# A change to a kernel

A Trainium2 kernel in raw Bass. Each change is traced through the code before it is run; then its result is given, and at the end why.

## The inputs

The reference program's inputs, by name, type and shape:

~~~text
L0_attn_a_x: float32 [16, 256, 128]
L0_attn_a_w_in: float32 [384, 128]
L0_attn_a_b_in: float32 [384]
L0_attn_a_w_out: float32 [128, 128]
L0_attn_a_b_out: float32 [128]
L0_attn_b_W_x: float32 [128, 96]
L0_attn_b_W_dt: float32 [64, 128]
L0_attn_b_b_dt: float32 [128]
L0_attn_b_A_log: float32 [128, 16]
L0_attn_b_D: float32 [128]
L0_attn_b_W_out: float32 [128, 128]
L0_attn_b_b_out: float32 [128]
L0_ffn_gate_w: float32 [128, 8]
L0_ffn_w1: float32 [8, 128, 512]
L0_ffn_w2: float32 [8, 512, 128]
~~~

## The kernel

This version passes the check below. Parts that the changes do not touch are left out, as marked.

~~~python
from contextlib import ExitStack
import concourse.bass as bass
from concourse import mybir
P = 128
F32 = mybir.dt.float32
F32R = mybir.dt.float32r
U32 = mybir.dt.uint32
I32 = mybir.dt.int32
ALU = mybir.AluOpType
ACT = mybir.ActivationFunctionType
AX = mybir.AxisListType
LN_EPS = 1e-5
SCAN_EPS = 1e-12
class Progress:
    def __init__(self, sem, events):
        self.sem, self.events, self.told = sem, events, 0
    def at(self, event, b):
        return self.sem, b * len(self.events) + (self.events.index(event) + 1)
    def done(self, event):
        assert self.events[self.told % len(self.events)] == event, (event, self.events[self.told % len(self.events)])
        self.told += 1
        return self.sem, 1
class Runs:
    def __init__(self, sem, events):
        self.sem, self.events, self.told = sem, events, 0
        self.flat = [(r, e) for r, names in enumerate(events) for e in names]
    def at(self, event, r):
        return self.sem, self.flat.index((r, event)) + 1
    def done(self, event, r):
        assert self.flat[self.told] == (r, event), (self.flat[self.told], r, event)
        self.told += 1
        return self.sem, 1
class Parts:
    def __init__(self, *parts):
        self.parts = parts
    def of(self, event):
        return next(p for p in self.parts if event in p.events)
    def at(self, event, b):
        return self.of(event).at(event, b)
    def done(self, event):
        return self.of(event).done(event)
def moe_hybrid_kernel(nc, x, wqkT, wvT, b_qk, b_v, woT, b_o, W_x, W_dt, b_dt, A_logT, D_skip, W_out, b_out2,
                      gate_w, w1, w2, out):
    NSEQ, L, D = x.shape
    T = L // P
    H = 16
    DH = D // H
    E, _, FF = w1.shape
    FC = FF // P
    R = W_dt.shape[0]
    N = A_logT.shape[0] // D
    SCALE = float(DH) ** -0.5
    assert D == P and T == 2 and FC == 4 and E == 8 and N == 16
# ... lines 54 to 60 stand in the diff
    def slots_of(ly, g):
        return GROUPS[ly][g] * T * K
    def blocks_of(ly, g):
        return (slots_of(ly, g) * P - E) // P + E
    def late(b):
        return b >= LATE
    def last_of_group(ly, b):
        g, q = group_of[ly][b]
        return q == GROUPS[ly][g] - 1
    RUNS = [(1, 0), (1, 1), (1, 2), (1, 3), (2, 0), (2, 1), (2, 2), (2, 3), (2, 4)]
    NBS = [blocks_of(*run) for run in RUNS]
    FIRST = [sum(NBS[:r]) for r in range(len(RUNS))]
    NSLOTS = [slots_of(*run) for run in RUNS]
# ... lines 74 to 79 stand in the diff
    CONSTS = 6 + 2 * E + NB + 1 + 2 * len(SEGS) + 3
    HG = 4
    LOW_COPY = (2, 1)
    CHUNKS = T * N * D // 512
    x_v = x.rearrange("b (c p) d -> b p c d", p=P)
    out_v = out.rearrange("b (c p) d -> b p c d", p=P)
    ctx = ExitStack()
    with ctx:
        def sb(name, shape, dt=F32):
            return ctx.enter_context(nc.sbuf_tensor(name, shape, dt))
        def bank(name):
            return ctx.enter_context(nc.psum_tensor(name, [P, 512], F32))
        def sem(name):
            return ctx.enter_context(nc.semaphore(name))
        ident = sb("ident", [P, P])
        upto = sb("upto", [P, P])
        seg = {n: sb(f"seg{n}", [P, E, n]) for n in SEGS}
        thr = sb("thr", [P, E])
        iotab = sb("iotab", [P, NB])
        after = sb("after", [P, P])
        ones = sb("ones", [P, P])
        iota8 = sb("iota8", [P, E])
        tick = sb("tick", [P, 3])
        copy_rows = sb("copy_rows", [P, 4])
        ln_eps = sb("ln_eps", [P, 1])
        scan_eps = sb("scan_eps", [P, 1])
        wqk_s = sb("wqk_s", [P, HG, 2, P])
# ... lines 107 to 120 left out
        X = sb("X", [P, NSEQ, T, P])
# ... lines 122 to 155 left out
        p_lv = sb("p_lv", [P, T])
        p_rs = sb("p_rs", [P, T])
        xnT = {1: sb("p_xnT", [P, L]), 2: sb("q_xnT", [P, L])}
        q_st = sb("q_st", [P, T, 6])
        q_mv = sb("q_mv", [P, T, 2])
        q_lv = sb("q_lv", [P, T])
        q_rs = sb("q_rs", [P, T])
        xnb, top, topi, eb, gbuf, pos, tw = ({} for _ in range(7))
        for ly in (1, 2):
            xnb[ly] = sb(f"xnb{ly}", [P, 2, GT[ly], P])
            top[ly] = sb(f"top{ly}", [P, GT[ly], 8])
            topi[ly] = sb(f"topi{ly}", [P, GT[ly], 8], U32)
            eb[ly] = sb(f"eb{ly}", [P, len(GROUPS[ly]), NB], I32)
            gbuf[ly] = sb(f"gbuf{ly}", [P, 2, T, K, P])
            pos[ly] = sb(f"pos{ly}", [P, len(GROUPS[ly]), GT[ly] * K], U32)
            tw[ly] = sb(f"tw{ly}", [P, len(GROUPS[ly]), GT[ly], K])
        tdiff = sb("tdiff", [P, GTM, K])
        texp = sb("texp", [P, GTM, K])
        tsum = sb("tsum", [P, GTM])
        trec = sb("trec", [P, GTM])
        hot_b = sb("hot", [P, E * GTM * K])
        inc_b = sb("inc", [P, E * GTM * K])
        rk_b = sb("rk", [P, E * GTM * K])
        gt = sb("gt", [P, E, E])
        nb = sb("nb", [P, E])
        iend = sb("iend", [P, E])
        ist = sb("ist", [P, E])
# ... lines 183 to 197 stand in the diff
        ma = bank("mix_bank")
        mp = bank("prep_bank")
        w_attn, w_scan, w_gate = (sem(f"w_{n}") for n in ("attn", "scan", "gate"))
        w_cat = sem("w_cat")
        w_ring = [sem(f"w_ring{n}") for n in range(WR)]
# ... lines 203 to 210 stand in the diff
        rounds = range(ROUNDS)
        GROUP_HALVES = range(1, 1 + HG)
        V_HALF = 5
        GATHER_HALVES = range(10, 14)
        ROUND_HALF = 3
        def round_of(half, later=0):
            return half - ROUND_HALF - later
        def round_bank(b, r):
            return r % 4 if b < SCAN_FIRST else r % 2
        attn_dve = Parts(Progress(sem("attn_ln_dve"), ["st0", "stats0", "stats1", "xn0", "xn"]),
                         Progress(sem("attn_qk_dve"), [f"qk{g}" for g in range(HG)] + ["v"]),
                         Progress(sem("attn_max_dve"), [f"max{r}" for r in rounds]),
                         Progress(sem("attn_sum_dve"), ["rz", "attsum", "o"]),
                         Progress(sem("attn_out_dve"), ["x1"]))
        attn_act = Parts(Progress(sem("attn_ln_act"), ["ln", "rstd"]),
                         Progress(sem("attn_qk_act"), ["xnT"] + [f"qk{g}" for g in range(HG)]),
                         Progress(sem("attn_exp_act"), [f"exp{r}" for r in rounds]),
                         Progress(sem("attn_out_act"), ["oT"]))
        attn_pe = Parts(Progress(sem("attn_qk_pe"), ["xnT"] + [f"qk{g}" for g in range(HG)] + ["v"]),
                        Progress(sem("attn_score_pe"), [f"score{r}" for r in rounds]),
                        Progress(sem("attn_out_pe"), ["oT", "out"]))
        attn_pool = Progress(sem("attn_pool"), ["xb"])
        chunks = range(CHUNKS)
        scan_dve = Parts(Progress(sem("scan_dve"), ["st0", "stats0", "stats1", "u0", "u", "dpre", "dneg", "delta", "du"]),
                         Progress(sem("scan_in_dve"), [f"P{k}" for k in chunks]),
                         Progress(sem("scan_out_dve"), [f"X{k}" for k in chunks]),
                         Progress(sem("scan_add_dve"), ["x3"]))
# ... lines 238 to 242 left out
                        Progress(sem("scan_sum_pe"), [f"S{k}" for k in chunks]),
                        Progress(sem("scan_out_pe"), ["yT", "out"]))
        late_pe = Progress(sem("late_pe"), [f"Y{k}" for k in chunks] + ["out"])
        late_act = Progress(sem("late_act"), ["yT"])
        scan_pool = Parts(Progress(sem("scan_pool"), ["uD", "xb"]),
                          Progress(sem("scan_arg_pool"), [f"arg{k}" for k in chunks]),
                          Progress(sem("scan_add_pool"), ["add1", "add2", "add3", "half0", "y0", "add5", "add6", "add7", "half1", "y1", "yD"]))
        ROUTE = ["diff", "hot", "sum", "rec", "w", "inc", "gt", "nb", "iend", "ist", "a1", "a2", "a3", "a4", "posf", "pos", "le", "cnt", "eb"]
        prep_dve, prep_act, prep_pe, route_dve, route_act, route_pe, comb_dve = ({} for _ in range(7))
        for ly in (1, 2):
            prep_dve[ly] = Parts(Progress(sem(f"prep{ly}_dve"), ["st0", "stats0", "stats1", "xn0", "xn"]),
                                 Progress(sem(f"prep{ly}_top_dve"), ["top0", "top1", "topi"]))
            prep_act[ly] = Parts(Progress(sem(f"prep{ly}_act"), ["ln", "rstd"]), Progress(sem(f"prep{ly}_xnT_act"), ["xnT"]))
            prep_pe[ly] = Progress(sem(f"prep{ly}_pe"), ["xnT", "lg"])
            route_dve[ly] = Progress(sem(f"route{ly}_dve"), ROUTE)
            route_act[ly] = Progress(sem(f"route{ly}_act"), ["texp"])
            route_pe[ly] = Progress(sem(f"route{ly}_pe"), ["cnt"])
            comb_dve[ly] = Progress(sem(f"comb{ly}_dve"), ["k0", "x"])
        def pair(r, j):
            return range(max(2 * j, 0), min(2 * j + 2, NBS[r]))
        PAIRS = [-(-n // 2) for n in NBS]
        run_pe = Runs(sem("run_pe"), [[e for j in range(PAIRS[r] + 1) for e in [f"dn{b}" for b in pair(r, j - 1)]
                                       + [f"T{b}" for b in pair(r, j)] + [f"up{b}" for b in pair(r, j)]] for r in range(len(RUNS))])
        run_act = Runs(sem("run_act"), [[f"h{b}" for b in range(n)] for n in NBS])
        run_dve = Runs(sem("run_dve"), [[e for j in range(PAIRS[r] + 1) for e in [f"o{b}" for b in pair(r, j - 1)]
                                         + [f"xT{b}" for b in pair(r, j)]] for r in range(len(RUNS))])
        def block_at(n):
# ... lines 270 to 293 stand in the diff
        def routed(n):
            return [(ly, group_of[ly][b][0]) for ly, b in [(1, tail_a.get(n))] + [(2, b) for b, _ in prepared(n)]
                    if b is not None and last_of_group(ly, b)]
        def last_prepared(n):
            return (prepared(n) or [(None, 0)])[-1][0]
        def run_events(n, half):
            events = []
            for r, run in enumerate(RUNS):
                p, h, halves = RUN_FIRST[run]
                k = (n - p) * HALVES + half - h
                steps = 2 * PAIRS[r] + 1
                events += [(r, s // 2, s % 2) for s in range(steps) if s * (halves - 1) // (steps - 1) == k]
            return events
        def turns(n, half):
            return [(r, j) for r, j, up in run_events(n, half) if not up]
        def ups(n, half):
            return [(r, j) for r, j, up in run_events(n, half) if up]
        assert all(len(run_events(n, half)) <= 1 for n in range(PHASES) for half in range(HALVES))
        def scatter_of(n):
            return routed(n - 1)
        def has(b):
            return not isinstance(b, int) or 0 <= b < NSEQ
        def wait_latest(eng, *uses):
            for progress, event, b in uses:
                if has(b):
                    eng.wait_ge(*progress.at(event, b))
                    return
        def run(phase):
            for n in range(PHASES):
                phase(n)
        bank_users = [[(b, r) for b in range(NSEQ) for r in rounds if round_bank(b, r) == n] for n in range(4)]
        def user_before(b, r):
            users = bank_users[round_bank(b, r)]
            i = users.index((b, r))
            return users[i - 1] if i else None
        def qk_bank(g):
            return (ma, mp)[g % 2]
        def by_expert(t, ly, g):
            return t[:, 0:E * slots_of(ly, g)].rearrange("p (e j) -> p e j", e=E)
        def exp_slot(k):
            return rings[:, k % SLOTS]
        def rec_slot(k):
            return rings[:, SLOTS + k]
        def quarter(k):
            return k // 4, slice((k % 4) * 512, (k % 4 + 1) * 512), range((k % 4) * 4, (k % 4) * 4 + 4)
        block = ctx.enter_context(nc.Block())
        @block.sync
        def _(sp):
            def load_block_weights(r, b):
                ly = RUNS[r][0]
                n = FIRST[r] + b
                if n >= WR:
                    before, at = block_at(n - WR)
                    sp.wait_ge(*run_pe.at(f"dn{at}", before))
                e = sp.value_load(eb[ly][0:1, RUNS[r][1], b:b + 1], min_val=0, max_val=E - 1)
                sp.dma_start(wring[:, n % WR].rearrange("p a f -> p (a f)"),
# ... lines 350 to 360 stand in the diff
                n = min(4, NBS[r] - 4 * j)
                sp.dma_start(yg[ly, g].rearrange("(b p) d -> p b d", p=P)[:, 4 * j:4 * j + n],
                             eos[:, j % 2, 0:n * P].rearrange("p (b d) -> p b d", d=P)).then_inc(s_yg[j % 2], 16)
            sp.dma_start(X[:, 0], x_v[0]).then_inc(s_xin[0], 16)
            for dst, src in ((wqk_s, wqkT), (wv_s, wvT), (bqk_s, b_qk), (wo_s, woT)):
                sp.dma_start(dst[:], src).then_inc(w_attn, 16)
            for dst, src in ((bv_s, b_v), (bo_s, b_o)):
                sp.dma_start(dst[:], src.partition_broadcast(P)).then_inc(w_attn, 16)
            sp.dma_start(gate_s[:], gate_w).then_inc(w_gate, 16)
            for b in range(1, NSEQ):
                sp.dma_start(X[:, b], x_v[b]).then_inc(s_xin[b], 16)
            for e in range(E):
                sp.dma_start(wcat[e][:, 0:FF], w1[e]).then_inc(w_cat, 16)
# ... lines 374 to 394 stand in the diff
        @block.gpsimd
        def _(pool):
            for dst, src in ((wx_s, W_x), (wdt_s, W_dt), (wout_s, W_out)):
                pool.dma_start(dst[:], src).then_inc(w_scan, 16)
            for dst, src in ((bdt_s, b_dt), (Abc, A_logT), (D_s, D_skip), (bout_s, b_out2)):
                pool.dma_start(dst[:], src.partition_broadcast(P)).then_inc(w_scan, 16)
            pool.memset(ident[:], 0.0).then_inc(c_pool, 1)
            pool.memset(upto[:], 1.0).then_inc(c_pool, 1)
            pool.memset(after[:], 1.0).then_inc(c_pool, 1)
            pool.memset(ones[:], 1.0).then_inc(c_pool, 1)
            for e in range(E):
                pool.memset(iota8[:, e:e + 1], float(e)).then_inc(c_pool, 1)
                pool.memset(thr[:, e:e + 1], float(P * e)).then_inc(c_pool, 1)
            for b in range(NB):
                pool.memset(iotab[:, b:b + 1], float(b)).then_inc(c_pool, 1)
            for n in SEGS:
                pool.memset(seg[n][:, :, 0:1], 0.0).then_inc(c_pool, 1)
                pool.memset(seg[n][:, :, 1:], 1.0).then_inc(c_pool, 1)
            pool.memset(stage[:], 0.0).then_inc(c_pool, 1)
            pool.memset(ln_eps[:], LN_EPS).then_inc(c_pool, 1)
            pool.memset(scan_eps[:], SCAN_EPS).then_inc(c_pool, 1)
            pool.wait_ge(c_pool, CONSTS - 3)
            pool.affine_select(out=ident[:], in_=ident[:], compare_op=ALU.not_equal, fill=1.0, base=0,
                               pattern=[[-1, P]], channel_multiplier=1).then_inc(c_pool, 1)
            pool.affine_select(out=upto[:], in_=upto[:], compare_op=ALU.is_ge, fill=0.0, base=0,
                               pattern=[[1, P]], channel_multiplier=-1).then_inc(c_pool, 1)
            pool.affine_select(out=after[:], in_=after[:], compare_op=ALU.is_gt, fill=0.0, base=0,
# ... lines 422 to 448 left out
                    pool.tensor_tensor(ysum[:], rec_slot(k - 1), rec_slot(k), ALU.add).then_inc(*scan_pool.done(f"add{k}"))
                    return
                pool.wait_ge(*scan_pool.at(f"add{k - 1}", b))
                pool.tensor_tensor(ysum[:], ysum[:], rec_slot(k), ALU.add).then_inc(*scan_pool.done(f"add{k}"))
                if k % 4 == 3:
                    pool.wait_ge(*scan_pool.at(f"add{k}", b))
                    pool.tensor_tensor(ysum[:, 0:2 * D], ysum[:, 0:2 * D], ysum[:, 2 * D:4 * D],
                                       ALU.add).then_inc(*scan_pool.done(f"half{c}"))
                    pool.wait_ge(*scan_pool.at(f"half{c}", b))
                    wait_latest(pool, (scan_pe, "yT", b - 2))
                    pool.tensor_tensor(y_b[:, b % 2, c], ysum[:, 0:D], ysum[:, D:2 * D], ALU.add).then_inc(*scan_pool.done(f"y{c}"))
            def scan_rest(b):
                pool.wait_ge(*scan_dve.at("u", b))
                if late(b - 2):
                    pool.wait_ge(*late_pe.at("Y7", b - 2 - LATE))
                else:
                    wait_latest(pool, (scan_pool, "yD", b - 2))
                pool.tensor_tensor(uD_b[:, b % 2], u_s[:], D_s[:].unsqueeze(1).broadcast_to([P, T, P]),
                                   ALU.mult).then_inc(*scan_pool.done("uD"))
                pool.tensor_tensor(X[:, b], X[:, b], bout_s[:].unsqueeze(1).broadcast_to([P, T, P]),
                                   ALU.add).then_inc(*scan_pool.done("xb"))
            def scan_skip(b):
                pool.wait_ge(*scan_pool.at("y1", b))
                y = y_b[:, b % 2]
                pool.tensor_tensor(y, y, uD_b[:, b % 2], ALU.add).then_inc(*scan_pool.done("yD"))
            def scatter_rows(ly, g, n):
# ... lines 475 to 487 stand in the diff
                if m == 0:
                    for n in range(2):
                        pool.wait_ge(s_yg[n], all_stored(r, n))
                    wait_latest(pool, (comb_dve[ly], "x", b - 2))
                c, k = m // K, m % K
                n = (q * T + c) * K + k
                pool.indirect_dma_start(gbuf[ly][:, b % 2, c, k], None, yg[ly, g],
                                        bass.IndirectOffsetOnAxis(ap=pos[ly][:, g, n:n + 1], axis=0)).then_inc(s_g[ly, b % 2], 16)
            def phase(n):
                a, c, cm, ct, cn = (m.get(p) for m, p in ((head, n), (front, n), (middle, n), (tail_s, n), (front, n + 1)))
                if n == 0:
                    pool.wait_ge(c_act, 1)
                    pool.tensor_scalar(Abc[:], Abc[:], -1.0, None, ALU.mult).then_inc(c_pool, 1)
                    pool.wait_ge(c_pool, CONSTS + 1)
                for half in range(HALVES):
                    if half == 0 and a is not None:
                        attn_residual(a)
                    if half % 2 == 0 and half >= 2 and cm is not None:
                        pool.wait_ge(*scan_dve.at(f"P{half // 2 - 1}", cm))
                    if half % 2 == 0 and half // 2 + 1 < CHUNKS and cm is not None:
                        scan_exponents(cm, half // 2 + 1)
                    if half == 14 and c is not None:
                        scan_exponents(c, 0)
                    if half == 0 and ct is not None:
                        pool.wait_ge(*scan_dve.at(f"P{CHUNKS - 1}", ct))
                    if half == 0 and ct is not None and not late(ct):
# ... lines 514 to 523 left out
                    for ly, g in scatter_of(n):
                        total = slots_of(ly, g)
                        spread = HALVES if cm is not None else 1
# ... lines 527 to 530 left out
                    for m in range(T * K):
                        for b in final_at(n, half, m):
                            gather_rows(2, b, m)
            run(phase)
        @block.scalar
        def _(act):
# ... lines 537 to 546 left out
            def attn_qk(b, g):
# ... lines 548 to 551 left out
                for n in range(2):
                    last = act.activation(qk[:, g, n, :], qk_bank(g)[:, n * L:(n + 1) * L], ACT.Identity, bias=bqk_m[:, g, n:n + 1],
                                          scale=copy_rows[:, LOW_COPY[n]:LOW_COPY[n] + 1])
                last.then_inc(*attn_act.done(f"qk{g}"))
            def attn_exp(b, r):
                act.wait_ge(*attn_dve.at(f"max{r}", b))
                s = sc[round_bank(b, r)]
                for c in range(T):
                    last = act.activation(s[:, c * L:(c + 1) * L], s[:, c * L:(c + 1) * L], ACT.Exp, bias=nmx_b[:, b % 2, c, r:r + 1],
                                          accum_out=Z_b[:, b % 2, c, r:r + 1])
                last.then_inc(*attn_act.done(f"exp{r}"))
# ... lines 563 to 606 left out
            def route_exp(ly, g):
                act.wait_ge(*route_dve[ly].at("diff", g))
                n = GROUPS[ly][g] * T
                act.activation(texp[:, 0:n], tdiff[:, 0:n], ACT.Exp).then_inc(*route_act[ly].done("texp"))
            def hidden(r, b):
                act.wait_ge(*run_pe.at(f"up{b}", r))
                act.activation(hid[:, b % 2], hb[b % 2][:], ACT.Relu).then_inc(*run_act.done(f"h{b}", r))
# ... lines 614 to 620 left out
            def phase(n):
                a, at, c, cm, ct = (m.get(n) for m in (head, tail_a, front, middle, tail_s))
                for half in range(HALVES):
# ... lines 624 to 637 left out
                    for b, later in prepared(n):
                        if half == 8 + later:
# ... lines 640 to 671 left out
                    if at is not None and round_of(half, 1) + HALVES in rounds:
                        attn_exp(at, round_of(half, 1) + HALVES)
# ... lines 674 to 679 left out
            run(phase)
        @block.vector
        def _(dve):
            dve.wait_ge(c_pool, CONSTS)
            dve.tensor_reduce(copy_rows[:], ident[:].rearrange("p (j r d) -> p r j d", j=HG, d=DH), AX.XY,
# ... lines 685 to 710 left out
            def attn_qk(b, g):
                dve.wait_ge(*attn_act.at(f"qk{g}", b))
                for n in range(2):
                    last = dve.scalar_tensor_tensor(out=qk[:, g, n, :], in0=qk_bank(g)[:, n * L:(n + 1) * L],
                                                    scalar=bqk_s[:, g, n:n + 1], in1=qk[:, g, n, :].bitcast(F32), op0=ALU.add,
                                                    op1=ALU.subtract)
                last.then_inc(*attn_dve.done(f"qk{g}"))
# ... lines 718 to 759 left out
            def scan_inputs(b, k):
                c, _, states = quarter(k)
                bc, du = bc_b[:, b % 2], du_b[:, b % 2]
                dve.wait_ge(*scan_act.at(f"L{k}", b))
                if k == 0:
                    dve.wait_ge(*scan_dve.at("du", b))
                    wait_latest(dve, (scan_pe, f"S{CHUNKS - 1}", b - 1))
                for n in states:
                    e = exp_slot(k)[:, (n % 4) * D:(n % 4 + 1) * D]
                    last = dve.scalar_tensor_tensor(out=Pw[:, c, n * D:(n + 1) * D], in0=e, scalar=bc[:, c, n:n + 1], in1=du[:, c, :], op0=ALU.mult, op1=ALU.mult)
                last.then_inc(*scan_dve.done(f"P{k}"))
            def scan_weigh(b, k):
                c, _, states = quarter(k)
                bc = bc_b[:, b % 2]
                dve.wait_ge(*scan_pe.at(f"S{k}", b))
                dve.wait_ge(*scan_act.at(f"r{k}", b))
                for n in states:
                    s = slice((n % 4) * D, (n % 4 + 1) * D)
                    last = dve.scalar_tensor_tensor(out=rec_slot(k)[:, s], in0=sc[2 + k % 2][:, s], scalar=bc[:, c, N + n:N + n + 1],
                                                    in1=rec_slot(k)[:, s], op0=ALU.mult, op1=ALU.mult)
                last.then_inc(*scan_dve.done(f"X{k}"))
            def scan_add(b):
                dve.wait_ge(*(late_pe.at("out", b - LATE) if late(b) else scan_pe.at("out", b)))
                dve.wait_ge(*scan_pool.at("xb", b))
                o = late_bank[b % 2][:, L:L + T * P] if late(b) else ma[:, 0:T * P]
                dve.tensor_tensor(X[:, b], o.rearrange("p (c d) -> p c d", c=T), X[:, b],
                                  ALU.add).then_inc(*scan_dve.done("x3"))
            def prep_stats(ly, b):
                dve.wait_ge(*(attn_dve.at("x1", b) if ly == 1 else scan_dve.at("x3", b)))
                stats(prep_dve[ly], b, *((p_st, p_mv) if ly == 1 else (q_st, q_mv)))
# ... lines 790 to 796 stand in the diff
                dve.wait_ge(*prep_pe[ly].at("lg", b))
                dve.memset(tick[:, 1:2], 0.0)
                for c in range(T):
                    dve.max(top[ly][:, q * T + c, :], mp[:, L + c * E:L + (c + 1) * E]).then_inc(*pr.done(f"top{c}"))
                dve.wait_ge(*pr.at("top1", b))
                dve.memset(tick[:, 2:3], 0.0)
                for c in range(T):
                    last = dve.max_index(topi[ly][:, q * T + c, :], top[ly][:, q * T + c, :], mp[:, L + c * E:L + (c + 1) * E])
                last.then_inc(*pr.done("topi"))
            def route_hot(ly, g):
                ro = route_dve[ly]
                dve.wait_ge(*prep_dve[ly].at("topi", sum(GROUPS[ly][:g + 1]) - 1))
                n = GROUPS[ly][g] * T
                dve.tensor_tensor(tdiff[:, 0:n], top[ly][:, 0:n, 0:K], top[ly][:, 0:n, 0:1].broadcast_to([P, n, K]),
                                  ALU.subtract).then_inc(*ro.done("diff"))
                dve.tensor_tensor(by_expert(hot_b, ly, g).rearrange("p e (c k) -> p e c k", k=K),
                                  topi[ly][:, 0:n, 0:K].unsqueeze(1).broadcast_to([P, E, n, K]),
                                  iota8[:].unsqueeze(2).unsqueeze(3).broadcast_to([P, E, n, K]), ALU.is_equal).then_inc(*ro.done("hot"))
            def route_weights(ly, g):
                ro = route_dve[ly]
                dve.wait_ge(*route_act[ly].at("texp", g))
                n = GROUPS[ly][g] * T
                dve.tensor_reduce(tsum[:, 0:n], texp[:, 0:n], AX.X, ALU.add).then_inc(*ro.done("sum"))
                dve.wait_ge(*ro.at("sum", g))
                dve.reciprocal(trec[:, 0:n], tsum[:, 0:n]).then_inc(*ro.done("rec"))
                dve.wait_ge(*ro.at("rec", g))
                dve.tensor_tensor(tw[ly][:, g, 0:n], texp[:, 0:n], trec[:, 0:n].unsqueeze(2).broadcast_to([P, n, K]),
# ... lines 824 to 848 left out
            def route_rows(ly, g):
# ... lines 850 to 857 left out
                dve.tensor_scalar(pos[ly][:, g, 0:w], posf[:, 0:w], -1.0, None, ALU.add).then_inc(*ro.done("pos"))
                dve.tensor_tensor(le[:], iend[:].unsqueeze(1).broadcast_to([P, NB, E]), iotab[:].unsqueeze(2).broadcast_to([P, NB, E]),
# ... lines 860 to 864 left out
            def combine(ly, b):
                cd, (g, q) = comb_dve[ly], group_of[ly][b]
                dve.wait_ge(s_g[ly, b % 2], 16 * T * K * (b // 2 + 1))
                dve.wait_ge(*(attn_dve.at("x1", b) if ly == 1 else scan_dve.at("x3", b)))
                for k in range(K):
                    if k:
                        dve.wait_ge(*cd.at("k0", b))
                    for c in range(T):
                        last = dve.scalar_tensor_tensor(out=X[:, b, c], in0=gbuf[ly][:, b % 2, c, k], scalar=tw[ly][:, g, q * T + c, k:k + 1],
                                                        in1=X[:, b, c], op0=ALU.mult, op1=ALU.add)
                    last.then_inc(*cd.done("k0" if k == 0 else "x"))
            def block_xT(r, b):
                dve.wait_ge(*run_pe.at(f"T{b}", r))
                dve.tensor_copy(xT[:, b % 2], hb[b % 2][:, 0:P]).then_inc(*run_dve.done(f"xT{b}", r))
            def block_out(r, b):
                j = b // 4
                dve.wait_ge(*run_pe.at(f"dn{b}", r))
# ... lines 882 to 884 left out
                dve.tensor_copy(eos[:, j % 2, o:o + P], hb[b % 2][:, 0:P]).then_inc(*run_dve.done(f"o{b}", r))
# ... lines 886 to 893 left out
            def phase(n):
                a, at, c, cm, ct = (m.get(n) for m in (head, tail_a, front, middle, tail_s))
                for half in range(HALVES):
# ... lines 897 to 924 left out
                    for b, later in prepared(n):
                        if half == (12 if later else 9):
# ... lines 927 to 955 left out
                    if at is not None and round_of(half) + HALVES in rounds:
                        attn_max(at, round_of(half) + HALVES)
# ... lines 958 to 960 left out
            run(phase)
        @block.tensor
        def _(pe):
# ... lines 964 to 968 left out
            def transposes(dst, src, progress, event):
                for c in range(T):
                    last = pe.transpose(dst[:, c * P:(c + 1) * P], src[:, c, :], ident[:])
                last.then_inc(*progress.done(event))
# ... lines 973 to 990 left out
            def token_products(dst, srcT, w, progress, event):
                for c in range(T):
                    last = pe.matmul(dst[:, c * P:(c + 1) * P], srcT[:, c * P:(c + 1) * P], w[:], start=True, stop=True)
                last.then_inc(*progress.done(event))
# ... lines 995 to 998 left out
            def attn_qk(n, b, g):
# ... lines 1000 to 1005 left out
                for w in range(2):
                    last = pe.matmul(qk_bank(g)[:, w * L:(w + 1) * L], wqk_s[:, g, w, :], a_xnT[:], start=True, stop=True)
                last.then_inc(*attn_pe.done(f"qk{g}"))
# ... lines 1009 to 1011 left out
            def attn_score(n, b, r):
# ... lines 1013 to 1015 left out
                if user_before(b, r):
                    before, last = user_before(b, r)
                    pe.wait_ge(*attn_act.at(f"exp{last}", before))
                rows = slice(32 * j, 32 * j + 3 * DH)
                for c in range(T):
                    last = pe.matmul(sc[round_bank(b, r)][:, c * L:(c + 1) * L], qk[rows, g, 0, c * P:(c + 1) * P], qk[rows, g, 1, :],
                                     start=True, stop=True)
                last.then_inc(*attn_pe.done(f"score{r}"))
# ... lines 1024 to 1040 left out
            def scan_xdbl(b):
                pe.wait_ge(*scan_act.at("uT", b))
                pe.matmul(ma[0:R, 0:L], wx_s[:, 0:R], uT[:], start=True, stop=True)
                for c in range(T):
                    o = L + c * 2 * N
                    last = pe.matmul(ma[:, o:o + 2 * N], uT[:, c * P:(c + 1) * P], wx_s[:, R:R + 2 * N], start=True, stop=True)
                last.then_inc(*scan_pe.done("xdbl"))
# ... lines 1048 to 1055 left out
            def scan_sums(b, k):
# ... lines 1057 to 1062 left out
                else:
                    before, last = bank_users[2 + k][-1]
                    pe.wait_ge(*attn_act.at(f"exp{last}", before))
# ... lines 1066 to 1068 left out
                for m, (w, v) in enumerate(products):
                    last = pe.matmul(sc[2 + k % 2][:], w[:], v, start=(m == 0), stop=(m == len(products) - 1))
                last.then_inc(*scan_pe.done(f"S{k}"))
            def late_sum(b, k):
# ... lines 1073 to 1079 left out
                if k % 4 == 0:
                    pe.wait_ge(*scan_pool.at("uD", b))
                    pe.matmul(y, uD_b[:, b % 2, c], ident[:], start=True, stop=False)
                pe.wait_ge(*scan_dve.at(f"X{k}", b))
                for n in range(4):
                    last = pe.matmul(y, rec_slot(k)[:, n * D:(n + 1) * D], ident[:], start=False, stop=(k % 4 == 3 and n == 3))
                last.then_inc(*late_pe.done(f"Y{k}"))
# ... lines 1087 to 1099 left out
                pe.wait_ge(*scan_act.at("yT", b))
                token_products(ma, yTs, wout_s, scan_pe, "out")
            def prep_xnT(n, ly, b):
                if ly == 1:
                    if prepared(n):
                        pe.wait_ge(*prep_dve[2].at("topi", prepared(n)[0][0]))
                elif len(prepared(n)) == 2 and b == prepared(n)[1][0]:
                    pe.wait_ge(*prep_dve[2].at("topi", b - 1))
                elif n in tail_a:
                    pe.wait_ge(*attn_dve.at("x1", tail_a[n]))
                else:
                    mp_free(n)
                pe.wait_ge(*prep_dve[ly].at("xn", b))
                g, q = group_of[ly][b]
                transposes(mp, xnb[ly][:, g % 2, q * T:(q + 1) * T], prep_pe[ly], "xnT")
            def prep_logits(ly, b):
                pe.wait_ge(*prep_act[ly].at("xnT", b))
                for c in range(T):
                    last = pe.matmul(mp[:, L + c * E:L + (c + 1) * E], xnT[ly][:, c * P:(c + 1) * P], gate_s[:], start=True, stop=True)
                last.then_inc(*prep_pe[ly].done("lg"))
            def route_counts(n, ly, g):
                if ly == 2 and n in tail_a:
                    pe.wait_ge(*prep_dve[1].at("topi", tail_a[n]))
                pe.wait_ge(*route_dve[ly].at("hot", g))
                w = E * slots_of(ly, g)
                h = hot_b[:, 0:w]
                pe.matmul(mp[:, 0:w], upto[:], h, start=True, stop=True)
# ... lines 1127 to 1139 stand in the diff
                pe.wait_ge(w_ring[n % WR], 16 * (n // WR + 1))
                for k in range(FC):
                    f = slice(k * P, (k + 1) * P)
                    last = pe.matmul(hb[b % 2][:, f], wring[:, n % WR, 0, f], xT[:, b % 2], start=True, stop=True)
                last.then_inc(*run_pe.done(f"up{b}", r))
            def block_down(r, b):
                n = FIRST[r] + b
                pe.wait_ge(*run_act.at(f"h{b}", r))
                for k in range(FC):
                    f = slice(k * P, (k + 1) * P)
                    last = pe.matmul(hb[b % 2][:, 0:P], hid[:, b % 2, f], wring[:, n % WR, 1, f], start=(k == 0), stop=(k == FC - 1))
                last.then_inc(*run_pe.done(f"dn{b}", r))
            def run_downs(n, half):
                for r, j in turns(n, half):
                    for b in pair(r, j - 1):
                        block_down(r, b)
            def run_half(n, half):
                for r, j in turns(n, half):
                    for b in pair(r, j):
                        block_T(r, b)
                for r, j in ups(n, half):
                    for b in pair(r, j):
                        block_up(r, b)
            def phase(n):
                a, at, c, cm, ct = (m.get(n) for m in (head, tail_a, front, middle, tail_s))
                for half in range(HALVES):
                    if half == 0 and a is not None:
# ... lines 1167 to 1183 left out
                    for b, later in prepared(n):
                        if half == 8 + later:
                            prep_xnT(n, 2, b)
                        if half == 9 + later:
# ... lines 1188 to 1212 left out
                    if at is not None and round_of(half) + HALVES in rounds:
                        attn_score(n, at, round_of(half) + HALVES)
                    run_half(n, half)
            run(phase)
_DRAM = ["x", "wqkT", "wvT", "b_qk", "b_v", "woT", "b_o", "W_x", "W_dt", "b_dt", "A_logT", "D", "W_out", "b_out",
         "gate_w", "w1", "w2"]
def kernel(**inputs):
# ... lines 1220 to 1224 left out
    D = a["L0_attn_a_x"].shape[-1]
# ... lines 1226 to 1248 left out
    for name in _DRAM:
        v = _np.ascontiguousarray(host[name])
        arrays[f"in_{name}"] = v
        args.append(nc.dram_tensor(f"in_{name}", v.shape, _mybir.dt.from_np(v.dtype), kind="ExternalInput").ap())
    shape = a["L0_attn_a_x"].shape
    args.append(nc.dram_tensor("out_0", shape, F32, kind="ExternalOutput").ap())
# ... lines 1255 to 1257 left out
~~~

## The check

Each version is built for the chip and then run in the instruction-level simulator with its race detector on. The run must end, and the outputs must be finite and agree with the reference within bounds. A version can fail by a data race, a semaphore race, a deadlock, NaN or inf, wrong values, a read of memory that it has not written, or a refusal by the build. The simulator fills memory that was never written with NaN and refuses most reads of bytes that still belong to an earlier tile. The race detector takes semaphore waits and drains, with what follows from them, as order. Queue order serves between TensorE's matmuls and transposes, except in the row-tile case below; on another engine it does not order a compute instruction's write after an earlier compute instruction's read, whatever the distance. It also counts as data races, when nothing orders them, two engines on one PSUM bank and 32-partition quadrant, reads included; two matmuls from different row tiles of one tiling mode into one bank and quadrant; and two Pool instructions in which different Q7 cores both read or both write the same 16 partitions, the cores being counted from each operand's start partition. A wait on an engine's compute instruction covers its earlier compute instructions. Most reads of SBUF or PSUM bytes last written under another tensor's name are refused, padding included.

## Change 1, to the kernel above

~~~diff
--- before.py
+++ after.py
@@ -54,7 +54,7 @@
     HALVES = 16
     ROUNDS = H
     K = 2
-    GROUPS = {1: (4, 4, 4, 4), 2: (6, 4, 2, 2, 2)}
+    GROUPS = {1: (4, 4, 4, 4), 2: (6, 4, 3, 2, 1)}
     group_of = {ly: [(g, q) for g, n in enumerate(sizes) for q in range(n)] for ly, sizes in GROUPS.items()}
     GT = {ly: T * max(sizes) for ly, sizes in GROUPS.items()}
     GTM = max(GT.values())
@@ -74,6 +74,10 @@
     NB = max(NBS)
     STORES = [-(-n // 4) for n in NBS]
     SEGS = sorted(set(NSLOTS))
+    RING = 6
+    ZEROS = 2 * -(-NB // (4 * RING))
+    CHUNK = [sum(STORES[:r]) for r in range(len(RUNS))]
+    EARLY = [RUNS.index(run) for run in ((2, 1), (2, 3), (2, 4))]
     WR = 4
     SCAN_FIRST = 9
     LATE = 7
@@ -183,15 +187,15 @@
         posf = sb("posf", [P, GTM * K])
         le = sb("le", [P, NB, E])
         cnt = sb("cnt", [P, NB])
-        stage = sb("stage", [P, NB, P])
+        stage = sb("stage", [P, 4 * RING, P])
         wring = sb("wring", [P, WR, 2, FF])
         xT = sb("xT", [P, 2, P])
         hid = sb("hid", [P, 2, FF])
         eos = sb("eos", [P, 2, 4 * P])
         wcat = nc.dram_tensor("wcat", [E, P, 2 * FF], F32).ap()
-        xg = nc.dram_tensor("xg", [NB * P, P], F32).ap()
+        xg = [nc.dram_tensor(f"xg{n}", [NB * P, P], F32).ap() for n in range(2)]
         yg = {(ly, n): nc.dram_tensor(f"yg{ly}{n}", [blocks_of(ly, n) * P, P], F32).ap() for ly, n in RUNS}
-        xg_v = xg.rearrange("(b p) d -> p b d", p=P)
+        xg_v = [x.rearrange("(b p) d -> p b d", p=P) for x in xg]
         hb = [bank("h_bank0"), bank("h_bank1")]
         sc = [bank(f"sc_bank{n}") for n in range(4)]
         late_bank = [sc[0][:, 0:512], sc[1][:, 0:512]]
@@ -203,8 +207,8 @@
         c_pool, c_dve, c_act = sem("const_pool"), sem("const_dve"), sem("const_act")
         s_xin = [sem(f"xin_loaded{n}") for n in range(NSEQ)]
         s_zero = sem("xg_zeroed")
-        s_scat = sem("rows_scattered")
-        s_xg = [sem(f"stage_loaded{n}") for n in range(max(STORES))]
+        s_scat = [sem(f"rows_scattered{n}") for n in range(2)]
+        s_xg = [sem(f"stage_loaded{n}") for n in range(RING)]
         s_yg = [sem(f"rows_stored{n}") for n in range(2)]
         s_g = {(ly, n): sem(f"gathered{ly}{n}") for ly in (1, 2) for n in range(2)}
         s_out = sem("out_stored")
@@ -270,24 +274,28 @@
             r = max(r for r in range(len(RUNS)) if FIRST[r] <= n)
             return r, n - FIRST[r]
         def rows_scattered(r):
-            return 16 * sum(NSLOTS[:r + 1])
-        def stage_loads(r, j):
-            return 16 * sum(1 for s in STORES[:r + 1] if j < s)
+            return s_scat[r % 2], 16 * sum(NSLOTS[r % 2:r + 1:2])
+        def stage_loaded(r, j):
+            m = CHUNK[r] + j
+            return s_xg[m % RING], 16 * (m // RING + 1)
+        def stage_slot(r, b):
+            return 4 * ((CHUNK[r] + b // 4) % RING) + b % 4
         def stores_done(r, j):
             return 16 * (sum(len(range(j % 2, s, 2)) for s in STORES[:r]) + j // 2 + 1)
         def all_stored(r, parity):
             return 16 * sum(len(range(parity, s, 2)) for s in STORES[:r + 1])
         RUN_FIRST = {(1, 0): (6, 0, 34), (1, 1): (10, 0, 38), (1, 2): (14, 0, 38), (1, 3): (18, 0, 34), (2, 0): (20, 4, 42),
-                     (2, 1): (23, 0, 26), (2, 2): (25, 0, 17), (2, 3): (26, 3, 17), (2, 4): (27, 4, 17)}
+                     (2, 1): (23, 0, 26), (2, 2): (25, 0, 22), (2, 3): (26, 7, 17), (2, 4): (27, 9, 13)}
         head, tail_a, front, middle, tail_s = ({} for _ in range(5))
         for b in range(NSEQ):
             head[b], tail_a[b + 1] = b, b
             n = SCAN_FIRST + b
             front[n], middle[n + 1], tail_s[n + 2] = b, b, b
-        FINAL_FIRST = [(23, 4), (24, 4), (25, 0), (25, 8), (26, 4), (26, 10), (27, 6), (28, 5)]
+        FINAL = [(23, 4, (0, 1)), (24, 4, (2, 3)), (25, 0, (4, 5)), (25, 5, (6, 7)), (25, 10, (8, 9)), (27, 1, (10, 11)), (27, 8, (12,)),
+                 (27, 12, (13, 14)), (28, 6, (15,))]
         PHASES = 29
         def final_at(n, half, later=0):
-            return [b for i, (p, h) in enumerate(FINAL_FIRST) for b in (2 * i, 2 * i + 1) if (n - p) * HALVES + half - h == later]
+            return [b for p, h, bs in FINAL for b in bs if (n - p) * HALVES + half - h == later]
         def prepared(n):
             early = tail_s.get(n - 1)
             return [(b, 0) for b in [early] if b is not None and not late(b)] + [(b, 2) for b in [tail_s.get(n)] if b is not None and late(b)]
@@ -350,11 +358,13 @@
                              wcat[bass.ds(e, 1)].rearrange("o p f -> p (o f)")).then_inc(w_ring[n % WR], 16)
             def load_stage(r, j):
                 if j == 0:
-                    sp.wait_ge(s_scat, rows_scattered(r))
-                    if r:
-                        sp.wait_ge(*run_pe.at(f"T{NBS[r - 1] - 1}", r - 1))
-                n = slice(4 * j, min(4 * j + 4, NBS[r]))
-                sp.dma_start(stage[:, n], xg_v[:, n]).then_inc(s_xg[j], 16)
+                    sp.wait_ge(*rows_scattered(r))
+                m = CHUNK[r] + j
+                if m >= RING:
+                    before = max(q for q in range(len(RUNS)) if CHUNK[q] <= m - RING)
+                    sp.wait_ge(*run_pe.at(f"T{min(4 * (m - RING - CHUNK[before]) + 3, NBS[before] - 1)}", before))
+                n, o = min(4, NBS[r] - 4 * j), 4 * (m % RING)
+                sp.dma_start(stage[:, o:o + n], xg_v[r % 2][:, 4 * j:4 * j + n]).then_inc(stage_loaded(r, j)[0], 16)
             def store_rows(r, j):
                 ly, g = RUNS[r]
                 sp.wait_ge(*run_dve.at(f"o{min(4 * j + 3, NBS[r] - 1)}", r))
@@ -374,21 +384,39 @@
                 sp.dma_start(wcat[e][:, FF:2 * FF].rearrange("f (k d) -> f k d", k=FC),
                              w2[e].rearrange("(k f) d -> f k d", f=P)).then_inc(w_cat, 16)
             sp.wait_ge(c_pool, CONSTS)
-            sp.dma_start(xg_v, stage[:]).then_inc(s_zero, 16)
+            for o in range(0, NB, 4 * RING):
+                n = min(4 * RING, NB - o)
+                for v in xg_v:
+                    sp.dma_start(v[:, o:o + n], stage[:, 0:n]).then_inc(s_zero, 16)
             sp.wait_ge(w_cat, 16 * 2 * E)
-            sp.wait_ge(s_zero, 16)
-            for r, (ly, g) in enumerate(RUNS):
+            sp.wait_ge(s_zero, 16 * ZEROS)
+            def begin(r):
+                ly, g = RUNS[r]
                 sp.wait_ge(*route_dve[ly].at("eb", g))
-                for b in range(WR):
+                load_stage(r, 0)
+                load_stage(r, 1)
+                for b in range(2):
                     load_block_weights(r, b)
-                for j in range(STORES[r]):
-                    load_stage(r, j)
+            for r in range(len(RUNS)):
+                if r not in EARLY:
+                    begin(r)
+                    for b in range(2, WR):
+                        load_block_weights(r, b)
+                load_stage(r, 2)
                 for b in range(WR, NBS[r]):
+                    if b % 4 == 0 and 3 <= b // 4 + 1 < STORES[r]:
+                        load_stage(r, b // 4 + 1)
                     load_block_weights(r, b)
                     if b % 4 == 3 and b >= 7:
                         store_rows(r, (b - 7) // 4)
-                for j in range((NBS[r] - 8) // 4 + 1, STORES[r]):
+                last = STORES[r] - 1
+                for j in range((NBS[r] - 8) // 4 + 1, last):
                     store_rows(r, j)
+                if r + 1 in EARLY:
+                    begin(r + 1)
+                    for b in range(2, WR):
+                        load_block_weights(r + 1, b)
+                store_rows(r, last)
             sp.wait_ge(s_out, 16 * NSEQ)
         W_ATTN = 16 * 6
         W_SCAN = 16 * 7
@@ -475,13 +503,13 @@
                 r = RUNS.index((ly, g))
                 if n == 0:
                     pool.wait_ge(*route_dve[ly].at("pos", g))
-                    if r:
-                        for j in range(STORES[r - 1]):
-                            pool.wait_ge(s_xg[j], stage_loads(r - 1, j))
+                    if r >= 2:
+                        for j in range(max(STORES[r - 2] - RING, 0), STORES[r - 2]):
+                            pool.wait_ge(*stage_loaded(r - 2, j))
                     else:
-                        pool.wait_ge(s_zero, 16)
-                pool.indirect_dma_start(xg, bass.IndirectOffsetOnAxis(ap=pos[ly][:, g, n:n + 1], axis=0),
-                                        xnb[ly][:, g % 2, n // K], None).then_inc(s_scat, 16)
+                        pool.wait_ge(s_zero, 16 * ZEROS)
+                pool.indirect_dma_start(xg[r % 2], bass.IndirectOffsetOnAxis(ap=pos[ly][:, g, n:n + 1], axis=0),
+                                        xnb[ly][:, g % 2, n // K], None).then_inc(s_scat[r % 2], 16)
             def gather_rows(ly, b, m):
                 g, q = group_of[ly][b]
                 r = RUNS.index((ly, g))
@@ -790,7 +818,7 @@
             def prep_norm(ly, b):
                 g, q = group_of[ly][b]
                 if q == 0 and g >= 2:
-                    dve.wait_ge(s_scat, rows_scattered(RUNS.index((ly, g - 2))))
+                    dve.wait_ge(*rows_scattered(RUNS.index((ly, g - 2))))
                 normalise(prep_dve[ly], prep_act[ly], b, *((p_mv, p_rs) if ly == 1 else (q_mv, q_rs)), xnb[ly][:, g % 2, q * T:(q + 1) * T], ("xn0", "xn"))
             def prep_top(ly, b):
                 pr, q = prep_dve[ly], group_of[ly][b][1]
@@ -1127,13 +1155,13 @@
                 pe.matmul(mp[:, w:2 * w], ones[:], h, start=True, stop=True).then_inc(*route_pe[ly].done("cnt"))
             def block_T(r, b):
                 if b % 4 == 0:
-                    pe.wait_ge(s_xg[b // 4], stage_loads(r, b // 4))
+                    pe.wait_ge(*stage_loaded(r, b // 4))
                 if b >= 2:
                     pe.wait_ge(*run_dve.at(f"o{b - 2}", r))
                 elif r:
                     last = NBS[r - 1]
                     pe.wait_ge(*run_dve.at(f"o{last - 2 + (b + last) % 2}", r - 1))
-                pe.transpose(hb[b % 2][:, 0:P], stage[:, b], ident[:]).then_inc(*run_pe.done(f"T{b}", r))
+                pe.transpose(hb[b % 2][:, 0:P], stage[:, stage_slot(r, b)], ident[:]).then_inc(*run_pe.done(f"T{b}", r))
             def block_up(r, b):
                 n = FIRST[r] + b
                 pe.wait_ge(*run_dve.at(f"xT{b}", r))
~~~

### Trace

1. Hunks in order.
   - `GROUPS[2]` becomes (6,4,3,2,1).
   - New constants `RING`, `ZEROS`, `CHUNK`, `EARLY`.
   - `stage` shrinks to 24 blocks, and `xg` and `xg_v` become pairs.
   - `s_scat` becomes two semaphores and `s_xg` six.
   - `rows_scattered`, `stage_loaded` and `stage_slot` are redefined.
   - `RUN_FIRST` and `FINAL` carry new timings, and `final_at` is rewritten.
   - `load_stage` follows the ring, and zeroing is done in pieces.
   - The SP loop gains `begin`, staggered loads and a late last store.
   - The scatter wait, the `prep_norm` wait and the `block_T` wait and slot are adapted.

2. Sizes. `blocks_of` gives slots+7. `NSLOTS` = 16,16,16,16,24,16,12,8,4. `NBS` = 23,23,23,23,31,23,19,15,11. `STORES` = 6,6,6,6,8,6,5,4,3. `CHUNK` = 0,6,12,18,24,32,38,43,47. `NB` stays 31. The group sizes sum to 16. `SEGS` grows from 3 to 5 entries, and both `CONSTS` and the memset loop use `SEGS`, so they agree. The two new seg tensors cost 512 bytes and `stage` gives back 3584. Semaphores fall by one net.

3. Zeroing. `range(0, 31, 24)` gives o=0 (n=24) and o=24 (n=7), each into two views, so four DMAs and 64 increments. `ZEROS` = 2*ceil(31/24) = 4, which agrees. The source `stage[:, 0:n]` is memset and covered by `sp.wait_ge(c_pool, CONSTS)`. Does a stage load overwrite it early? `sp.wait_ge(s_zero, 16 * ZEROS)` stands before any `begin`. Runs 0 and 1, the first writers of the two `xg` tensors, also wait for that value on Pool.

4. Ring reuse. Chunk m=6 (run 1, j=0) waits for T of chunk 0: `before`=0, block min(3,22)=3. Chunk 30 (run 4, j=6) waits for chunk 24, T3 of run 4. Chunk 43 (run 7, j=0) waits for chunk 37, which is run 5, j=5: min(23,22)=22. Chunk 49 waits for chunk 43, T3 of run 7. The PE reads `4*((CHUNK[r]+b//4)%6)+b%4`, the slot that `o` gives. A DMA on `s_xg[m%6]` starts only after the previous one on it was waited for by the PE's T, so the 16 increments of two loads never mix.

5. Are all chunks loaded, and before SP waits on their users? `begin` loads j=0,1 and the loop head j=2. The inner loop loads j=b//4+1 at b=8,12,...: run 4 gets j=3..7 (b=8..24), run 6 j=3,4, run 7 j=3, run 8 none (it has three). Weights b wait for `dn{b-4}`. At b=8 that is dn4, which needs T5 at most, chunk 1. T of block 12 needs chunk 3, loaded at b=8. No SP wait precedes the load it needs.

6. Stores. In run 6 (19) the loop stores j=0,1,2, the tail `range(3,4)` stores 3, then `last`=4. Run 8 (11): 0, then 1, then 2. Run 4 (31): 0..5, 6, 7. Each is stored once. The odd counts 5 and 3 are new: run 7 j=0 reuses `eos` half 0 after run 6 j=4. The guard in lines 882 to 884 is left out. `stores_done` and `all_stored` count by parity over every earlier run, so they handle an odd count.

7. Scatter against loads on `xg`. Run r waits for `stage_loaded(r-2, j)`, j from max(STORES-6,0). For r=6, run 4's j=2..7 are waited for; j=0,1 share semaphores with j=6,7 at lower counts, so they are covered. Loads of run r wait for `rows_scattered(r)`: r=5 sums `NSLOTS[1:6:2]` = 48, times 16. Scatter r+2 cannot begin before the loads of r, which waited for all of scatter r, so one semaphore never carries two runs at once. Rows not scattered hold finite zeros or older rows and are not gathered.

8. Group timing. Layer-2 groups end at b=5,9,12,14,15, prepared in phases 17,20,23,25,26; scatters come in 18,21,24,26,27. `prep_norm` for g=4 (b=15, phase 26) waits for scatter of run 6 (phase 24). For g=3 (b=13, phase 24) it waits for run 5 (phase 21). Is routing in consecutive phases 25 and 26 a hazard for the shared `hot_b` and `texp`? Layer 1 in phase 16 and layer 2 in phase 17 already need those buffers one phase apart, and `route_exp` waits for the new "diff". The full route chain is partly left out.

9. Run placement in halves. Run 4: 324–365; run 5: 368–393; run 6: 400–421; run 7: 423–439; run 8: 441–453. Steps 33,25,21,17,13 fit 42,26,22,17,13 halves, so the one-event assertion holds. Gathers: 4,5 at 400; 6 to 9 at 405 and 410 (run 5 done at 393); 10,11 at 433; 12 at 440; 13,14 at 444; 15 at 454, with phases ending at 464. Each is after its run. The combine and output halves are left out.

10. Does the early `begin` deadlock? `begin(5)` and the weight loads after it need scatter 5 (phase 21) and dn27..30 of run 4. The withheld store is run 4's j=7. Run 4's outputs need only stores up to j=5, issued before. `begin(7)` needs scatter 7 at the start of Pool phase 26, which needs routing in phase 25. The gathers that want run 6's last store come at (27,1), later on Pool. `begin(8)` needs scatter 8, in phase 27 ahead of half 1. The gathers for 13,14 that want run 7's last store come at (27,12). Weights 0..3 of each new run need the old run's last four downs, whose outputs need no withheld store. No cycle.

11. Gather spacing in phase 25 drops from 8 to 5 halves. Pool at half 5 waits for combine of b=4 while it must still issue exponents for half 6. By then arguments up to k=3 are issued (half 4). A cycle would need DVE to demand argument 4 before that combine. The combine's half is left out; the gathers for 4 end at half 3, so a combine a few halves on closes it. This stays the main uncertainty.

12. Gather order by parity: 10,11, then 12, 13,14, 15. `s_g` counts 16*4*(b//2+1) in increasing b, so splitting the pairs does no harm; `wait_latest(... "x", b - 2)` guards `gbuf`.

13. Weighing. No fault appears in the printed lines. The riskiest new access is the ring's overwrite of `stage`, closed by `sp.wait_ge(*run_pe.at(f"T{min(...)}", before))`. The residual risk is a deadlock or a missed event in left-out schedule lines. The forecast is a pass.

Verdict before the run: it passes the check (chance of passing: 82 in 100).

### Result

The version passed the check. It also gave the right result on a Trainium2 chip.

## Why change 1 passed

A near version failed with a semaphore race:

~~~text
SemaphoreRace: Pool (I-4111) increments semaphore 128:rows_scattered from 1024 to 1040 and is not ordered after SP (I-1203)'s wait for it >= 1024, which can be met by Pool (I-3999) (incremented it to 784), Pool (I-4002) (incremented it to 800), Pool (I-4011) (incremented it to 816), Pool (I-4014) (incremented it to 832), Pool (I-4030) (incremented it to 848), Pool (I-4033) (incremented it to 864), Pool (I-4043) (incremented it to 880), Pool (I-4046) (incremented it to 896), Pool (I-4052) (incremented it to 912), Pool (I-4055) (incremented it to 928), Pool (I-4061) (incremented it to 944), Pool (I-4070) (incremented it to 960), Pool (I-4079) (incremented it to 976), Pool (I-4085) (incremented [cut]
~~~

From that version to this one:

~~~diff
--- before.py
+++ after.py
@@ -208,5 +208,5 @@
         s_xin = [sem(f"xin_loaded{n}") for n in range(NSEQ)]
         s_zero = sem("xg_zeroed")
-        s_scat = sem("rows_scattered")
+        s_scat = [sem(f"rows_scattered{n}") for n in range(2)]
         s_xg = [sem(f"stage_loaded{n}") for n in range(RING)]
         s_yg = [sem(f"rows_stored{n}") for n in range(2)]
@@ -275,5 +275,5 @@
             return r, n - FIRST[r]
         def rows_scattered(r):
-            return 16 * sum(NSLOTS[:r + 1])
+            return s_scat[r % 2], 16 * sum(NSLOTS[r % 2:r + 1:2])
         def stage_loaded(r, j):
             m = CHUNK[r] + j
@@ -359,5 +359,5 @@
             def load_stage(r, j):
                 if j == 0:
-                    sp.wait_ge(s_scat, rows_scattered(r))
+                    sp.wait_ge(*rows_scattered(r))
                 m = CHUNK[r] + j
                 if m >= RING:
@@ -510,5 +510,5 @@
                         pool.wait_ge(s_zero, 16 * ZEROS)
                 pool.indirect_dma_start(xg[r % 2], bass.IndirectOffsetOnAxis(ap=pos[ly][:, g, n:n + 1], axis=0),
-                                        xnb[ly][:, g % 2, n // K], None).then_inc(s_scat, 16)
+                                        xnb[ly][:, g % 2, n // K], None).then_inc(s_scat[r % 2], 16)
             def gather_rows(ly, b, m):
                 g, q = group_of[ly][b]
@@ -819,5 +819,5 @@
                 g, q = group_of[ly][b]
                 if q == 0 and g >= 2:
-                    dve.wait_ge(s_scat, rows_scattered(RUNS.index((ly, g - 2))))
+                    dve.wait_ge(*rows_scattered(RUNS.index((ly, g - 2))))
                 normalise(prep_dve[ly], prep_act[ly], b, *((p_mv, p_rs) if ly == 1 else (q_mv, q_rs)), xnb[ly][:, g % 2, q * T:(q + 1) * T], ("xn0", "xn"))
             def prep_top(ly, b):
~~~

The place where the near version broke was the scatter counter. Two `xg` buffers let run r's scatter wait only for the loads of run r-2, so Pool can scatter run r+1 while SP has yet to pass its wait for run r.

With one counter, SP's wait for run 3 is 16 * (16+16+16+16) = 1024, and the increments the message lists from 784 belong to run 3 (768 came before). The increment from 1024 to 1040 is run 4's first scatter. Of the stage loads, Pool had waited only for those up to run 2, by `stage_loaded(2, j)`, and nothing put SP's wait for run 3, or the completion of run 3's scatters, before it. The message names the wait: the increment "is not ordered after" it. Order after the increments that the wait counted would also have served.

Here `s_scat[r % 2]` gives run 4 the counter of runs 0 and 2, and run 3 the other one. The next increments on run 3's counter are run 5's, and those follow `pool.wait_ge(*stage_loaded(r - 2, j))` for run 3, whose loads SP issues after `sp.wait_ge(*rows_scattered(r))`.

The kernel before the change kept one counter safely because Pool waited for every load of run r-1 before scattering run r.

The trace in hindsight. Step 7 decided it: "one semaphore never carries two runs at once", argued through the loads of run r. In the near version run r+1 adds to the same counter and does not wait for those loads. It recounts correctly: 16+16+16 = 48 slots for run 5's counter. Step 13 ranks the ring overwrite as riskiest; the near run failed elsewhere, on the counter that step 7 had closed.

Steps 6, 8 and 11 lean on left-out lines: the `eos` guard, the route chain and the half in which combine stands. The pass settles those doubts for this schedule in the simulator, and the stated chip run gave the right result.

To carry over. When double buffering lets a producer run one round ahead, check that each increment of its completion counter is still ordered after the consumer's wait for the earlier round, or after the increments which that wait counts; a counter per buffer, tied to that buffer's reuse wait, gave that order here.
